# DLRM tower: one more embedding table moved from row gathers to the one-hot matmul path, with the pairing, row-copy and timeline constants retuned

A Trainium2 kernel in raw Bass, reviewed for correctness before it was run.

## The reference

~~~python
import numpy as np
import jax
import jax.numpy as jnp
def _softmax(x, axis=-1):
    return jax.nn.softmax(x, axis=axis)
def _gelu(x):
    return jax.nn.gelu(x, approximate=True)
def _silu(x):
    return jax.nn.silu(x)
def _sigmoid(x):
    return jax.nn.sigmoid(x)
def _layernorm(x, axis=-1, eps=1e-05):
    m = jnp.mean(x, axis=axis, keepdims=True)
    v = jnp.var(x, axis=axis, keepdims=True)
    return (x - m) / jnp.sqrt(v + eps)
def _scatter_add(tgt, idx, src, axis=0):
    return tgt.at[idx].add(src)
def _segment_sum(src, seg, n):
    return jax.ops.segment_sum(src, seg, n)
kernel_name = 'mk_dlrm_tower_d1_rec_r8_766735'
def setup_inputs(seed: int=0):
    np.random.seed(seed)
    _w = jnp.asarray
    def _rec_inputs():
        import jax
        import jax.numpy as jnp
        _tk = jax.random.key(seed)
        ids = jnp.stack([jax.random.randint(jax.random.fold_in(_tk, 200 + f), (512,), 0, v, jnp.int32) for f, v in enumerate([12500, 125000, 1250, 12500, 1000, 1000, 1000, 12500, 12500, 1250, 12500, 1250, 1000, 1250, 1250, 1250, 1000, 12500, 1250, 12500, 12500, 1250, 1250, 1000, 1250, 1250])], axis=1)
        tbl_0 = 0.05 * jax.random.normal(jax.random.fold_in(_tk, 500 + 0), (12500, 128), jnp.float32)
        tbl_1 = 0.05 * jax.random.normal(jax.random.fold_in(_tk, 500 + 1), (125000, 128), jnp.float32)
        tbl_2 = 0.05 * jax.random.normal(jax.random.fold_in(_tk, 500 + 2), (1250, 128), jnp.float32)
        tbl_3 = 0.05 * jax.random.normal(jax.random.fold_in(_tk, 500 + 3), (12500, 128), jnp.float32)
        tbl_4 = 0.05 * jax.random.normal(jax.random.fold_in(_tk, 500 + 4), (1000, 128), jnp.float32)
        tbl_5 = 0.05 * jax.random.normal(jax.random.fold_in(_tk, 500 + 5), (1000, 128), jnp.float32)
        tbl_6 = 0.05 * jax.random.normal(jax.random.fold_in(_tk, 500 + 6), (1000, 128), jnp.float32)
        tbl_7 = 0.05 * jax.random.normal(jax.random.fold_in(_tk, 500 + 7), (12500, 128), jnp.float32)
        tbl_8 = 0.05 * jax.random.normal(jax.random.fold_in(_tk, 500 + 8), (12500, 128), jnp.float32)
        tbl_9 = 0.05 * jax.random.normal(jax.random.fold_in(_tk, 500 + 9), (1250, 128), jnp.float32)
        tbl_10 = 0.05 * jax.random.normal(jax.random.fold_in(_tk, 500 + 10), (12500, 128), jnp.float32)
        tbl_11 = 0.05 * jax.random.normal(jax.random.fold_in(_tk, 500 + 11), (1250, 128), jnp.float32)
        tbl_12 = 0.05 * jax.random.normal(jax.random.fold_in(_tk, 500 + 12), (1000, 128), jnp.float32)
        tbl_13 = 0.05 * jax.random.normal(jax.random.fold_in(_tk, 500 + 13), (1250, 128), jnp.float32)
        tbl_14 = 0.05 * jax.random.normal(jax.random.fold_in(_tk, 500 + 14), (1250, 128), jnp.float32)
        tbl_15 = 0.05 * jax.random.normal(jax.random.fold_in(_tk, 500 + 15), (1250, 128), jnp.float32)
        tbl_16 = 0.05 * jax.random.normal(jax.random.fold_in(_tk, 500 + 16), (1000, 128), jnp.float32)
        tbl_17 = 0.05 * jax.random.normal(jax.random.fold_in(_tk, 500 + 17), (12500, 128), jnp.float32)
        tbl_18 = 0.05 * jax.random.normal(jax.random.fold_in(_tk, 500 + 18), (1250, 128), jnp.float32)
        tbl_19 = 0.05 * jax.random.normal(jax.random.fold_in(_tk, 500 + 19), (12500, 128), jnp.float32)
        tbl_20 = 0.05 * jax.random.normal(jax.random.fold_in(_tk, 500 + 20), (12500, 128), jnp.float32)
        tbl_21 = 0.05 * jax.random.normal(jax.random.fold_in(_tk, 500 + 21), (1250, 128), jnp.float32)
        tbl_22 = 0.05 * jax.random.normal(jax.random.fold_in(_tk, 500 + 22), (1250, 128), jnp.float32)
        tbl_23 = 0.05 * jax.random.normal(jax.random.fold_in(_tk, 500 + 23), (1000, 128), jnp.float32)
        tbl_24 = 0.05 * jax.random.normal(jax.random.fold_in(_tk, 500 + 24), (1250, 128), jnp.float32)
        tbl_25 = 0.05 * jax.random.normal(jax.random.fold_in(_tk, 500 + 25), (1250, 128), jnp.float32)
        _rk = jax.random.fold_in(_tk, 7)
        r_dense = -0.000520686 + 1.00062 * jax.random.normal(jax.random.fold_in(_rk, 101), (512, 128), jnp.float32)
        W_top1 = 0.0456912 * jax.random.normal(jax.random.fold_in(_tk, 801), (479, 512), jnp.float32)
        W_top2 = 0.0441942 * jax.random.normal(jax.random.fold_in(_tk, 802), (512, 256), jnp.float32)
        W_top3 = 0.0625 * jax.random.normal(jax.random.fold_in(_tk, 803), (256, 1), jnp.float32)
        b_top1 = jnp.zeros((512,), jnp.float32)
        b_top2 = jnp.zeros((256,), jnp.float32)
        return (r_dense, ids, tbl_0, tbl_1, tbl_2, tbl_3, tbl_4, tbl_5, tbl_6, tbl_7, tbl_8, tbl_9, tbl_10, tbl_11, tbl_12, tbl_13, tbl_14, tbl_15, tbl_16, tbl_17, tbl_18, tbl_19, tbl_20, tbl_21, tbl_22, tbl_23, tbl_24, tbl_25, W_top1, b_top1, W_top2, b_top2, W_top3)
    r_dense, ids, tbl_0, tbl_1, tbl_2, tbl_3, tbl_4, tbl_5, tbl_6, tbl_7, tbl_8, tbl_9, tbl_10, tbl_11, tbl_12, tbl_13, tbl_14, tbl_15, tbl_16, tbl_17, tbl_18, tbl_19, tbl_20, tbl_21, tbl_22, tbl_23, tbl_24, tbl_25, W_top1, b_top1, W_top2, b_top2, W_top3 = _rec_inputs()
    def _L0_rec_setup():
        import jax, jax.numpy as jnp
        import numpy as np
        B, NUM_EMBS, D = (2048, 26, 128)
        key = jax.random.key(seed)
        k1, k2 = jax.random.split(key)
        dense = jax.random.normal(k1, (B, D), dtype=jnp.float32)
        embs = jax.random.normal(k2, (B, NUM_EMBS, D), dtype=jnp.float32)
        return {'dense': dense, 'embs': embs}
    _L0_rec_all = _L0_rec_setup()
    _L0_rec_in = {k: v for k, v in _L0_rec_all.items() if k in ()}
    del _L0_rec_all
    return {'r_dense': r_dense, 'ids': ids, 'tbl_0': tbl_0, 'tbl_1': tbl_1, 'tbl_2': tbl_2, 'tbl_3': tbl_3, 'tbl_4': tbl_4, 'tbl_5': tbl_5, 'tbl_6': tbl_6, 'tbl_7': tbl_7, 'tbl_8': tbl_8, 'tbl_9': tbl_9, 'tbl_10': tbl_10, 'tbl_11': tbl_11, 'tbl_12': tbl_12, 'tbl_13': tbl_13, 'tbl_14': tbl_14, 'tbl_15': tbl_15, 'tbl_16': tbl_16, 'tbl_17': tbl_17, 'tbl_18': tbl_18, 'tbl_19': tbl_19, 'tbl_20': tbl_20, 'tbl_21': tbl_21, 'tbl_22': tbl_22, 'tbl_23': tbl_23, 'tbl_24': tbl_24, 'tbl_25': tbl_25, 'W_top1': W_top1, 'b_top1': b_top1, 'W_top2': W_top2, 'b_top2': b_top2, 'W_top3': W_top3}
def reference(r_dense, ids, tbl_0, tbl_1, tbl_2, tbl_3, tbl_4, tbl_5, tbl_6, tbl_7, tbl_8, tbl_9, tbl_10, tbl_11, tbl_12, tbl_13, tbl_14, tbl_15, tbl_16, tbl_17, tbl_18, tbl_19, tbl_20, tbl_21, tbl_22, tbl_23, tbl_24, tbl_25, W_top1, b_top1, W_top2, b_top2, W_top3):
    import jax
    import jax.numpy as jnp
    def _L0_rec_ref(dense, embs):
        import jax, jax.numpy as jnp
        import numpy as np
        B, NUM_EMBS, D = (2048, 26, 128)
        T = jnp.concatenate([dense[:, None, :], embs], axis=1)
        N = T.shape[1]
        Z = jnp.einsum('bnd,bmd->bnm', T, T)
        iu0, iu1 = jnp.triu_indices(N, k=1)
        return Z[:, iu0, iu1]
    e = jnp.stack([tbl_0[ids[:, 0]], tbl_1[ids[:, 1]], tbl_2[ids[:, 2]], tbl_3[ids[:, 3]], tbl_4[ids[:, 4]], tbl_5[ids[:, 5]], tbl_6[ids[:, 6]], tbl_7[ids[:, 7]], tbl_8[ids[:, 8]], tbl_9[ids[:, 9]], tbl_10[ids[:, 10]], tbl_11[ids[:, 11]], tbl_12[ids[:, 12]], tbl_13[ids[:, 13]], tbl_14[ids[:, 14]], tbl_15[ids[:, 15]], tbl_16[ids[:, 16]], tbl_17[ids[:, 17]], tbl_18[ids[:, 18]], tbl_19[ids[:, 19]], tbl_20[ids[:, 20]], tbl_21[ids[:, 21]], tbl_22[ids[:, 22]], tbl_23[ids[:, 23]], tbl_24[ids[:, 24]], tbl_25[ids[:, 25]]], axis=1)
    z = _L0_rec_ref(r_dense, e)
    z = z.reshape(z.shape[0], -1)
    h = jnp.concatenate([z, r_dense], axis=1)
    h = jnp.maximum(h @ W_top1 + b_top1, 0.0)
    h = jnp.maximum(h @ W_top2 + b_top2, 0.0)
    y = h @ W_top3
    return y
_drawn_inputs = setup_inputs
def setup_inputs(seed=0):
    import zlib
    import numpy as np
    out = dict(_drawn_inputs(seed))
    spreads = {'b_top1': (0.0, 0.1), 'b_top2': (0.0, 0.1)}
    factors = {}
    for name, (base, spread) in spreads.items():
        noise = np.random.default_rng([zlib.crc32(name.encode()), seed]).standard_normal(out[name].shape)
        drawn = base * np.exp(spread * noise) if base else spread * noise
        out[name] = jnp.asarray(drawn.astype(out[name].dtype))
    for name, factor in factors.items():
        out[name] = (out[name] * factor).astype(out[name].dtype)
    return out
~~~

## The kernel before

This version passed the check below.

~~~python
from contextlib import ExitStack
import concourse.bass as bass
from concourse import mybir
P = 128
BATCH = 512
TILES = BATCH // P
D = 128
SIZES = [12500, 125000, 1250, 12500, 1000, 1000, 1000, 12500, 12500, 1250, 12500, 1250, 1000, 1250, 1250, 1250, 1000,
         12500, 1250, 12500, 12500, 1250, 1250, 1000, 1250, 1250]
FIELDS = len(SIZES)
PLACES = FIELDS + 1
PAD = 32
SAMPLES = 4
H1 = 512
H2 = 256
ONEHOT = [4, 5, 6, 12, 16, 2, 9, 11, 13, 14, 15, 18, 21]
K_OH = len(ONEHOT)
OH_ROWS = P
OH_CHUNKS = [-(-SIZES[f] // OH_ROWS) for f in ONEHOT]
KINDS = sorted(set(OH_CHUNKS))
MOST = max(OH_CHUNKS)
TABLES = 5
VECTOR_ROWS = [(2, 1), (2, 3), (3, 1), (3, 3)]
IDS = 6
HEADED = 2
HEAD = 3
PARTS = 3
HOTS = 8
SINGLES = 3
GROUP = 4
CHUNKS_PER_ROW = 3
CHUNKS_BEHIND = 14
GATHER_AFTER = {41: ("gram", 4)}
ACT_EVERY = 5
ACT_TABLES = [4, 6, 7, 8, 9, 10, 11, 12]
DENSE_AFTER = 5
COPIED_AFTER = 8
ROWS_AFTER = {4: [(0, 0)], 5: [(0, 1)], 6: [(0, 2)], 7: [(0, 3)], 8: [(1, 0)], 9: [(1, 1)], 10: [(1, 2)], 11: [(1, 3)]}
GATHERED = [f for f in range(FIELDS) if f not in ONEHOT]
PLACE_FIELDS = ONEHOT + GATHERED
FIRST = 1 + K_OH
ROW_TILES = TILES
LOOKUP_BANKS = 6
GROUPS = [(a, min(4, PLACES - a)) for a in range(FIRST, PLACES, 4)]
CHUNKS = 3
QUADS = P // PAD
LOW = FIELDS - QUADS * CHUNKS
SMALL = LOW - QUADS * CHUNKS
HIGH_ROWS = [LOW + CHUNKS * (g + 1) for g in range(QUADS)]
LOW_ROWS = [LOW - CHUNKS * g for g in range(QUADS)]
LOW_AT = [PAD - n for n in LOW_ROWS]
SMALL_AT = [PAD * (QUADS - SMALL + n) + HIGH_ROWS[QUADS - SMALL + n] for n in range(SMALL)]
MOVES = QUADS + SMALL
SCALAR_MOVES = 2
SHARED_MOVES = 3
PIECES = H2 // P
BLOCKS = H1 // P
BIAS_AT = PAD + HIGH_ROWS[1]
HALVES = 2
COUPLE = 2
COUPLED = PAD + FIELDS
GRAM_BANKS = 4
BANK = 512
QH = P // SAMPLES // HALVES
ACT_SAMPLES = 2
WARM_UP = 19
LOW_PARTS = {(i, 5 if i < SINGLES else 4 if OH_CHUNKS[i] == 8 else 6): (i + 1, 0, OH_CHUNKS[i + 1])
             for i in range(1, K_OH - 1)}
LOW_PARTS.update({(0, 0): (0, 0, HEAD), (0, 4): (0, HEAD, OH_CHUNKS[0]), (0, 5): (1, 0, HEAD),
                  (1, 1): (1, HEAD, OH_CHUNKS[1])})
def timeline():
    steps = []
    for i in range(K_OH):
        steps.append(("onehot", 0, i))
        steps += [("rows", t, g) for t, g in ROWS_AFTER.get(i, [])]
    steps += [("burst", 0, 0), ("gram", 0, 0), ("rows", 2, 0), ("rows", 2, 1), ("burst", 0, 1), ("gram", 0, 1),
              ("rows", 2, 2), ("dense", 0, 0), ("burst", 1, 0), ("gram", 1, 0), ("rows", 2, 3), ("burst", 1, 1),
              ("gram", 1, 1), ("layer1", 0, 0), ("layer1", 0, 1), ("rows", 3, 0), ("layer2", 0, 0), ("dense", 1, 0),
              ("layer1", 1, 0), ("layer1", 1, 1), ("rows", 3, 1), ("layer2", 1, 0), ("burst", 2, 0), ("gram", 2, 0),
              ("rows", 3, 2), ("burst", 2, 1), ("gram", 2, 1), ("rows", 3, 3), ("dense", 2, 0), ("burst", 3, 0),
              ("gram", 3, 0), ("burst", 3, 1), ("gram", 3, 1), ("layer1", 2, 0), ("layer1", 2, 1), ("dense", 3, 0),
              ("layer2", 2, 0), ("layer1", 3, 0), ("layer2", 3, 0), ("turn", 0, 0), ("layer3", 3, 0)]
    return steps
STEPS = timeline()
def banks_filled(step):
    return sum(kind == "rows" for kind, _, _ in STEPS[:STEPS.index(step) + 1])
def rows_copied(n, vector):
    made = [(t, g) for kind, t, g in STEPS if kind == "rows"][:n]
    return sum((step in VECTOR_ROWS) == vector for step in made)
def first_hot(i):
    return sum(OH_CHUNKS[:i])
def ends_group(k):
    return k % GROUP == GROUP - 1 or k + 1 in [first_hot(i + 1) for i in range(K_OH)]
def groups_used(n):
    return sum(ends_group(k) for k in range(n - 1)) + 1
def chunks_first(j):
    return min(j * CHUNKS_PER_ROW - CHUNKS_BEHIND, first_hot(K_OH))
def split_parts(i, c):
    return i + min(i, HEADED) + (1 if i >= HEADED or c < HEAD else 2)
def by_both(t, u):
    return t == TILES - 1 and u % 2 == 1
def units_ready(t, u):
    if by_both(t, u):
        return u // 2 + 1
    return t + 1 + (u // 2 if t == TILES - 1 else 0)
def pair_of(i):
    return i if i < SINGLES else i - (i - SINGLES) % 2
def field_of(i, c):
    return i if i < SINGLES else pair_of(i) + c % 2
def row_chunk(i, c):
    return c if i < SINGLES else (i - pair_of(i)) * OH_CHUNKS[i] // 2 + c // 2
def looked_up(f):
    return first_hot(f + 1 if f < SINGLES else pair_of(f) + 2)
def ids_slot(f):
    return f if f < SINGLES else (f - SINGLES + IDS - 2) % IDS
def ids_free(f):
    return max(SINGLES - 1, f - IDS + 2)
TABLE_OF = [i for i in range(K_OH) for _ in range(OH_CHUNKS[i])]
HOT_FIRST = [k for k, i in enumerate(TABLE_OF) if i < SINGLES or (k - first_hot(i)) % 2 == 0]
def hot_width(m):
    return 1 if TABLE_OF[HOT_FIRST[m]] < SINGLES else 2
def by_scalar(m):
    i = TABLE_OF[HOT_FIRST[m]]
    if i < SINGLES:
        return m % ACT_EVERY == ACT_EVERY - 1
    return i in ACT_TABLES and HOT_FIRST[m] + 2 == first_hot(i + 1)
def hots_made(m, scalar):
    return sum(by_scalar(x) == scalar for x in range(m + 1))
def dlrm_tower(nc, dense, ids, ids_oh, tbls, small, w1, w2, tail, ends, out):
    f32, f32r, i32 = mybir.dt.float32, mybir.dt.float32r, mybir.dt.int32
    ALU, ACT = mybir.AluOpType, mybir.ActivationFunctionType
    with ExitStack() as ctx:
        def sb(name, shape, dt=f32):
            return ctx.enter_context(nc.sbuf_tensor(name, shape, dt))
        def pb(name, shape):
            return ctx.enter_context(nc.psum_tensor(name, shape, f32))
        def sem(name):
            return ctx.enter_context(nc.semaphore(name))
        idx = sb("idx", [P, TILES, len(GATHERED)], i32)
        dense_t = sb("dense_t", [D, BATCH])
        rows = sb("rows", [P, ROW_TILES, len(GATHERED), D])
        XT = sb("XT", [P, BATCH, PAD])
        Zt = sb("Zt", [P, TILES, CHUNKS, P])
        w1_sb = sb("w1_sb", [P, CHUNKS + 1, H1])
        w2_sb = sb("w2_sb", [P, BLOCKS, H2])
        tail_sb = sb("tail_sb", [P, 2, PIECES])
        ident = sb("ident", [P, P])
        ends_sb = sb("ends_sb", [P, 2, H2])
        y_column = sb("y_column", [P, TILES - 1])
        y = sb("y", [1, P])
        y_rows = sb("y_rows", [TILES - 1, P])
        ids_bc = sb("ids_bc", [OH_ROWS, IDS, BATCH], i32)
        rownum_i = sb("rownum_i", [OH_ROWS, len(KINDS), MOST], i32)
        rownum = sb("rownum", [OH_ROWS, len(KINDS), MOST])
        minus_row = sb("minus_row", [OH_ROWS, len(KINDS), MOST])
        table = sb("table", [OH_ROWS, TABLES, MOST * D])
        t_hi = sb("t_hi", [OH_ROWS, PARTS, MOST * D], f32r)
        t_lo = sb("t_lo", [OH_ROWS, PARTS, MOST * D], f32r)
        hot = sb("hot", [OH_ROWS, HOTS, BATCH], f32r)
        apart = sb("apart", [OH_ROWS, 2, 2 * BATCH])
        Zlow = table.rearrange("p t w -> p (t w)")[0:LOW, 0:2 * LOW * P].rearrange("p (t n b) -> p t n b", t=2, n=LOW)
        past_low = table.rearrange("p t w -> p (t w)")[:, 2 * LOW * P:2 * LOW * P + 2 * H2]
        h2 = past_low[:, 0:H2].rearrange("p (v b) -> p v b", v=PIECES)
        h2_sum_sb = past_low[:, H2:2 * H2]
        h1 = apart[:, :, 0:H1].rearrange("p t (u b) -> p t u b", b=P)
        tp = pb("tp", [P, 2, BATCH])
        work = pb("work", [P, LOOKUP_BANKS, BANK])
        gr = work[:, 0:GRAM_BANKS, :].rearrange("p (h k) (q n) -> p h (k q) n", h=HALVES, n=COUPLE * PAD)
        l2 = work[:, GRAM_BANKS, :]
        l1 = work[:, GRAM_BANKS + 1, :].rearrange("p (u b) -> p u b", b=P)
        idx_in, dense_in, w1_in, w2_in = sem("idx_in"), sem("dense_in"), sem("w1_in"), sem("w2_in")
        ids_in = [sem(f"ids_in{i}") for i in range(K_OH)]
        tail_in = [sem(f"tail_in{i}") for i in range(HEADED)]
        table_in = [sem(f"table_in{i}") for i in range(K_OH)]
        rows_in = [[sem(f"rows_in{t}_{g}") for g in range(len(GROUPS))] for t in range(TILES)]
        low_in = [sem(f"low_in{t}") for t in range(TILES)]
        tail_in_last, ends_in = sem("tail_in_last"), sem("ends_in")
        low_in_pool, y_out = sem("low_in_pool"), sem("y_out")
        ident_zero, ident_ready, xt_ready, zt_ready = (
            sem("ident_zero"), sem("ident_ready"), sem("xt_ready"), sem("zt_ready"))
        iota_ready, rownum_ready = sem("iota_ready"), sem("rownum_ready")
        hi_ready, lo_ready, apart_ready = sem("hi_ready"), sem("lo_ready"), sem("apart_ready")
        hot_dve, hot_act, hot_used = sem("hot_dve"), sem("hot_act"), sem("hot_used")
        lookup_copied, last_copied, dense_copied = sem("lookup_copied"), sem("last_copied"), sem("dense_copied")
        lookup_dve = sem("lookup_dve")
        tp_full, tp_act, tp_dve = sem("tp_full"), sem("tp_act"), sem("tp_dve")
        gram_full, gram_dve, gram_act = sem("gram_full"), sem("gram_dve"), sem("gram_act")
        burst_done = sem("burst_done")
        low_dve, low_act = sem("low_dve"), sem("low_act")
        l1_part, l1_full, h1_ready, l2_full = sem("l1_part"), sem("l1_full"), sem("h1_ready"), sem("l2_full")
        h1_act, h2_act = sem("h1_act"), sem("h2_act")
        h2_sum, h2_ready, l3_full, y_ready = sem("h2_sum"), sem("h2_ready"), sem("l3_full"), sem("y_ready")
        turn_full, rows_ready, last_ready = sem("turn_full"), sem("rows_ready"), sem("last_ready")
        def lookup_bank(i):
            return work[:, (i - K_OH) % LOOKUP_BANKS, :]
        def l1_block(t, u):
            if t < TILES - 1:
                return l1[:, u, :]
            if u < COUPLE:
                return tp[:, u, 0:P]
            return work[:, u - COUPLE, 0:P]
        def l2_block(t, v):
            if t < TILES - 1:
                return l2[:, 0:H2] if t < TILES - 2 else work[:, GRAM_BANKS + 1, 0:H2]
            return work[:, GRAM_BANKS - 1 - v, 0:P]
        l3 = tp[0:1, 0, P:2 * P]
        y_turned = tp[0:TILES - 1, 1, P:2 * P]
        block = ctx.enter_context(nc.Block())
        def low_stars(queue, t, quadrants, moved):
            queue.wait_ge(low_dve, HALVES * (t + 1))
            queue.wait_ge(low_act, HALVES * (t + 1))
            queue.wait_ge(zt_ready, 1)
            for g in quadrants:
                n = LOW_ROWS[g]
                queue.dma_start(Zt[PAD * g + LOW_AT[g]:PAD * (g + 1), t, :, :].rearrange("n c b -> n (c b)"),
                                Zlow[0:n, t % 2, n - CHUNKS:n, :].rearrange("n c b -> n (c b)")).then_inc(moved, 16)
        @block.sync
        def _(sp):
            def table_ids(i):
                n = 1 if i < SINGLES else 2
                if i >= SINGLES + 2:
                    sp.wait_ge(hot_used, groups_used(first_hot(ids_free(i))))
                sp.dma_start(ids_bc[:, ids_slot(i):ids_slot(i) + n, :],
                             ids_oh[i:i + n, :, :].rearrange("f p b -> p f b")).then_inc(ids_in[i], 16)
            sp.dma_start(idx[:], ids.rearrange("p (t f) -> p t f", t=TILES)).then_inc(idx_in, 16)
            table_ids(0)
            for i in range(K_OH):
                n = OH_CHUNKS[i]
                if i >= TABLES:
                    sp.wait_ge(lo_ready, split_parts(i - TABLES, MOST))
                for part, (c0, c1) in enumerate([(0, HEAD), (HEAD, n)] if i < HEADED else [(0, n)]):
                    if i == 0 and part == 0:
                        continue
                    sp.dma_start(table[:, i % TABLES, c0 * D:c1 * D],
                                 small[i][:, c0 * D:c1 * D]).then_inc(table_in[i] if part == 0 else tail_in[i], 16)
                if i > 0 and pair_of(i) == i:
                    table_ids(i)
                if i == DENSE_AFTER:
                    sp.dma_start(dense_t[:], dense).then_inc(dense_in, 16)
            sp.dma_start(w1_sb[:], w1).then_inc(w1_in, 16)
            sp.dma_start(w2_sb[:], w2.rearrange("(j p) k -> p j k", p=P)).then_inc(w2_in, 16)
            sp.dma_start(tail_sb[:], tail).then_inc(tail_in_last, 16)
            sp.dma_start(ends_sb[:], ends.broadcast_to((P, 2 * H2)).rearrange("p (e k) -> p e k", e=2)).then_inc(ends_in, 16)
            for t in range(TILES):
                low_stars(sp, t, range(QUADS - (SHARED_MOVES if t == TILES - 1 else SCALAR_MOVES)), low_in[t])
                for n, at in enumerate(SMALL_AT):
                    sp.dma_start(Zt[at:at + 1, t, n:SMALL, :],
                                 Zlow[n:n + 1, t % 2, n:SMALL, :]).then_inc(low_in[t], 16)
            sp.wait_ge(rows_ready, 1)
            sp.dma_start(out[0:(TILES - 1) * P, :].rearrange("(t p) o -> t (p o)", t=TILES - 1), y_rows[:]).then_inc(y_out, 16)
            sp.wait_ge(last_ready, 1)
            sp.dma_start(out[(TILES - 1) * P:BATCH, :].rearrange("p o -> o p"), y[:]).then_inc(y_out, 16)
            sp.wait_ge(y_out, 16 * 2)
        @block.gpsimd
        def _(pool):
            nc.gpsimd.memset(ident[:], 0.0).then_inc(ident_zero, 1)
            for v, n in enumerate(KINDS):
                nc.gpsimd.iota(rownum_i[:, v, :], pattern=[[1, MOST]], base=0,
                               channel_multiplier=n).then_inc(iota_ready, 1)
            pool.wait_ge(ident_zero, 1)
            nc.gpsimd.affine_select(out=ident[:], in_=ident[:], compare_op=ALU.not_equal, fill=1.0, base=0,
                                    pattern=[[-1, P]], channel_multiplier=1).then_inc(ident_ready, 1)
            nc.gpsimd.memset(Zt[:], 1.0).then_inc(zt_ready, 1)
            def row_turn(j):
                if 0 < chunks_first(j) and chunks_first(j - 1) < first_hot(K_OH):
                    pool.wait_ge(hot_used, groups_used(chunks_first(j)))
                if j in GATHER_AFTER:
                    kind, n = GATHER_AFTER[j]
                    if kind == "burst":
                        pool.wait_ge(burst_done, n)
                    else:
                        pool.wait_ge(gram_full, n)
            pool.wait_ge(idx_in, 16)
            for t in range(TILES):
                for g, (a, n) in enumerate(GROUPS):
                    for place in range(a, a + n):
                        f = PLACE_FIELDS[place - 1]
                        row_turn(t * len(GATHERED) + place - FIRST)
                        nc.gpsimd.indirect_dma_start(
                            rows[:, t, place - FIRST, :], None, tbls[f],
                            bass.IndirectOffsetOnAxis(ap=idx[:, t, place - FIRST:place - FIRST + 1], axis=0)).then_inc(rows_in[t][g], 16)
            low_stars(nc.gpsimd, TILES - 1, range(QUADS - SHARED_MOVES, QUADS), low_in_pool)
        @block.tensor
        def _(pe):
            banks, halves = 0, 0
            def from_dense(t, u):
                nc.tensor.matmul(l1_block(t, u), w1_sb[:, CHUNKS, u * P:(u + 1) * P], dense_t[:, t * P:(t + 1) * P],
                                 start=t == TILES - 1 or u == 0, stop=False)
            def from_pairs(t, u):
                for c in range(CHUNKS):
                    last = nc.tensor.matmul(l1_block(t, u), w1_sb[:, c, u * P:(u + 1) * P],
                                            Zt[:, t, c, :], start=False,
                                            stop=c == CHUNKS - 1 and (t == TILES - 1 or u == BLOCKS - 1))
                return last
            def couples(t, i, half, first, end):
                for q in range(first, end):
                    for s in range(0, SAMPLES, COUPLE):
                        b = t * P + (i * SAMPLES + s) * QH + COUPLE * q
                        last = nc.tensor.matmul(gr[PAD * s:PAD * s + COUPLED, half, q, 0:COUPLE * FIELDS],
                                                XT[:, b:b + COUPLE, :].rearrange("d s n -> d (s n)")[:, 0:COUPLED],
                                                XT[:, b:b + COUPLE, 1:PLACES], start=True, stop=True)
                return last
            def rows_moved(n):
                if rows_copied(n, False):
                    pe.wait_ge(tp_act, rows_copied(n, False))
                if rows_copied(n, True):
                    pe.wait_ge(tp_dve, rows_copied(n, True))
            pe.wait_ge(ident_ready, 1)
            for _ in range(WARM_UP):
                nc.tensor.transpose(l1[:, 0, :], ident[:], ident[:])
            for kind, t, i in STEPS:
                tile = slice(t * P, (t + 1) * P)
                bank = banks % 2
                if kind == "rows":
                    if banks >= 2:
                        rows_moved(banks - 1)
                    banks += 1
                if kind == "rows":
                    a, n = GROUPS[i]
                    pe.wait_ge(rows_in[t][i], 16 * n)
                    for j in range(n):
                        last = nc.tensor.transpose(tp[:, bank, j * P:(j + 1) * P],
                                                   rows[:, t, a + j - FIRST, :], ident[:])
                    last.then_inc(tp_full, 1)
                elif kind == "onehot":
                    n = OH_CHUNKS[i]
                    if i + 1 >= LOOKUP_BANKS and pair_of(i) == i:
                        pe.wait_ge(lookup_copied, i - LOOKUP_BANKS + 2)
                    for c in range(n):
                        k = first_hot(i) + c
                        if c == 0 or (i < HEADED and c == HEAD):
                            pe.wait_ge(hi_ready, split_parts(i, c))
                            pe.wait_ge(lo_ready, split_parts(i, c))
                        if k in HOT_FIRST:
                            m = HOT_FIRST.index(k)
                            pe.wait_ge(hot_act if by_scalar(m) else hot_dve, hots_made(m, by_scalar(m)))
                        bank = lookup_bank(field_of(i, c))
                        nc.tensor.matmul(bank, t_hi[:, i % PARTS, c * D:(c + 1) * D], hot[:, k % HOTS, :],
                                         start=row_chunk(i, c) == 0, stop=False)
                        last = nc.tensor.matmul(bank, t_lo[:, i % PARTS, c * D:(c + 1) * D],
                                                hot[:, k % HOTS, :], start=False, stop=row_chunk(i, c) == n - 1)
                        if ends_group(k):
                            last.then_inc(hot_used, 1)
                elif kind == "burst":
                    rows_moved(banks_filled(("rows", t, len(GROUPS) - 1)))
                    if halves == 0:
                        pe.wait_ge(lookup_copied, K_OH - 2)
                        pe.wait_ge(last_copied, 1)
                        pe.wait_ge(lookup_dve, 1)
                        pe.wait_ge(dense_copied, 1)
                        pe.wait_ge(xt_ready, 1)
                    if halves >= HALVES:
                        pe.wait_ge(gram_dve, halves - HALVES + 1)
                        pe.wait_ge(gram_act, halves - HALVES + 1)
                    couples(t, i, halves % HALVES, 0, QH // 2).then_inc(burst_done, 1)
                elif kind == "gram":
                    couples(t, i, halves % HALVES, QH // 2, QH).then_inc(gram_full, 1)
                    halves += 1
                elif kind == "dense":
                    if t == 0:
                        pe.wait_ge(lookup_copied, K_OH - 1)
                        pe.wait_ge(lookup_dve, 2)
                        pe.wait_ge(w1_in, 16)
                        pe.wait_ge(dense_in, 16)
                    elif t < TILES - 1:
                        pe.wait_ge(h1_ready, t)
                    else:
                        pe.wait_ge(gram_dve, HALVES * TILES - 1)
                        pe.wait_ge(gram_act, HALVES * TILES - 1)
                        rows_moved(banks)
                    for u in range(BLOCKS):
                        from_dense(t, u)
                elif kind == "layer1" and t == TILES - 1:
                    pe.wait_ge(gram_dve, HALVES * TILES)
                    pe.wait_ge(gram_act, HALVES * TILES)
                    pe.wait_ge(low_in[t], 16 * (MOVES - SHARED_MOVES))
                    pe.wait_ge(low_in_pool, 16 * SHARED_MOVES)
                    for u in range(BLOCKS):
                        from_pairs(t, u).then_inc(l1_full, 1)
                elif kind == "layer1":
                    if i == 0:
                        pe.wait_ge(gram_dve, HALVES * (t + 1))
                        pe.wait_ge(gram_act, HALVES * (t + 1))
                        pe.wait_ge(low_in[t], 16 * MOVES)
                    for u in range(i * BLOCKS // 2, (i + 1) * BLOCKS // 2):
                        last = from_pairs(t, u)
                    last.then_inc(l1_part, 1)
                elif kind == "layer2" and t < TILES - 1:
                    if t == 0:
                        pe.wait_ge(w2_in, 16)
                    elif t == 1:
                        pe.wait_ge(y_ready, 1)
                    pe.wait_ge(h1_ready, t + 1)
                    for u in range(BLOCKS):
                        last = nc.tensor.matmul(l2_block(t, 0), h1[:, t % 2, u, :], w2_sb[:, u, :], start=u == 0,
                                                stop=u == BLOCKS - 1)
                    last.then_inc(l2_full, 1)
                elif kind == "layer2":
                    for v in range(PIECES):
                        for u in range(BLOCKS):
                            if by_both(t, u):
                                pe.wait_ge(h1_act, units_ready(t, u))
                            else:
                                pe.wait_ge(h1_ready, units_ready(t, u))
                            last = nc.tensor.matmul(l2_block(t, v), w2_sb[:, u, v * P:(v + 1) * P],
                                                    h1[:, t % 2, u, :], start=u == 0, stop=u == BLOCKS - 1)
                        last.then_inc(l2_full, 1)
                elif kind == "layer3":
                    for v in range(PIECES):
                        if v == 0:
                            pe.wait_ge(h2_ready, 1)
                        else:
                            pe.wait_ge(h2_act, 1)
                        last = nc.tensor.matmul(l3, tail_sb[:, 1, v:v + 1], h2[:, v, :], start=v == 0,
                                                stop=v == PIECES - 1)
                    last.then_inc(l3_full, 1)
                elif kind == "turn":
                    pe.wait_ge(y_ready, TILES - 1)
                    nc.tensor.transpose(y_turned, y_column[:], ident[:]).then_inc(turn_full, 1)
        def column(s):
            return s % COUPLE * FIELDS
        def copy_low(copy, t, h, half, s):
            first = h * SAMPLES * QH + s // COUPLE * COUPLE * QH + s % COUPLE
            end = first + COUPLE * QH - 1
            return copy(Zlow[:, t % 2, :, first:end:COUPLE],
                        gr[PAD * s:PAD * s + LOW, half, :, column(s):column(s) + LOW].rearrange("n q m -> n m q"))
        def copy_high(copy, t, h, half, s):
            first = h * SAMPLES * QH + s // COUPLE * COUPLE * QH + s % COUPLE
            end = first + COUPLE * QH - 1
            for g, n in enumerate(HIGH_ROWS):
                last = copy(Zt[PAD * g:PAD * g + n, t, :, first:end:COUPLE],
                            gr[PAD * s:PAD * s + n, half, :, column(s) + n - CHUNKS:column(s) + n].rearrange("n q c -> n c q"))
            return last
        def copy_rows(copy, t, g):
            a, n = GROUPS[g]
            bank = (banks_filled(("rows", t, g)) - 1) % 2
            return copy(XT[:, t * P:(t + 1) * P, a:a + n],
                        tp[:, bank, 0:n * P].rearrange("p (n b) -> p b n", n=n))
        @block.scalar
        def _(act):
            halves = 0
            def high_part(i, c0, c1):
                act.wait_ge(tail_in[i] if i < HEADED and c0 else table_in[i], 16)
                if i >= PARTS:
                    act.wait_ge(hot_used, groups_used(first_hot(i - PARTS + 1)))
                nc.scalar.copy(t_hi[:, i % PARTS, c0 * D:c1 * D],
                               table[:, i % TABLES, c0 * D:c1 * D]).then_inc(hi_ready, 1)
            mine = [m for m in range(len(HOT_FIRST)) if by_scalar(m)]
            def mine_in(i):
                return [m for m in mine if TABLE_OF[HOT_FIRST[m]] == i]
            def distance(j):
                k, n = HOT_FIRST[mine[j]], hot_width(mine[j])
                i = TABLE_OF[k]
                f = field_of(i, 0)
                act.wait_ge(ids_in[f], 16)
                act.wait_ge(rownum_ready, 2)
                if j >= 2:
                    act.wait_ge(hot_act, j - 1)
                c = row_chunk(i, k - first_hot(i))
                nc.scalar.activation(apart[:, j % 2, 0:n * BATCH].rearrange("p (f b) -> p f b", f=n),
                                     ids_bc[:, ids_slot(f):ids_slot(f) + n, :], ACT.Abs,
                                     bias=minus_row[:, KINDS.index(OH_CHUNKS[i]), c:c + 1]).then_inc(apart_ready, 1)
            def one_hot(m):
                j = mine.index(m)
                k, n = HOT_FIRST[m], hot_width(m)
                act.wait_ge(apart_ready, j + 1)
                if k >= HOTS:
                    act.wait_ge(hot_used, groups_used(k + n - HOTS))
                nc.scalar.activation(hot[:, k % HOTS:k % HOTS + n, :],
                                     apart[:, j % 2, 0:n * BATCH].rearrange("p (f b) -> p f b", f=n), ACT.Relu, bias=1.0,
                                     scale=-1.0).then_inc(hot_act, 1)
                if 0 < j < len(mine) - 1:
                    distance(j + 1)
            def copy_lookups(f):
                act.wait_ge(hot_used, groups_used(looked_up(f)))
                if f == K_OH - 1:
                    nc.scalar.copy(XT[:, 0:P, 1 + f], lookup_bank(f)[:, 0:P]).then_inc(last_copied, 1)
                    nc.scalar.copy(XT[:, P:BATCH, 1 + f], lookup_bank(f)[:, P:BATCH]).then_inc(lookup_copied, 1)
                else:
                    nc.scalar.copy(XT[:, :, 1 + f], lookup_bank(f)).then_inc(lookup_copied, 1)
            nc.scalar.dma_start(table[:, 0, 0:HEAD * D], small[0][:, 0:HEAD * D]).then_inc(table_in[0], 16)
            high_part(0, 0, HEAD)
            distance(0)
            high_part(0, HEAD, OH_CHUNKS[0])
            one_hot(mine_in(0)[0])
            high_part(1, 0, HEAD)
            distance(1)
            high_part(1, HEAD, OH_CHUNKS[1])
            for kind, t, i in STEPS:
                if kind == "onehot":
                    rest = mine_in(i)[1:]
                    if rest and i < HEADED:
                        one_hot(rest[0])
                    if i + 1 < SINGLES:
                        one_hot(mine_in(i + 1)[0])
                    if i + 2 < K_OH:
                        high_part(i + 2, 0, OH_CHUNKS[i + 2])
                    if i >= SINGLES:
                        for m in mine_in(i):
                            one_hot(m)
                    if 0 < i <= SINGLES:
                        copy_lookups(i - 1)
                    elif i > SINGLES + 1:
                        copy_lookups(i - 2)
                    if i == K_OH - 1:
                        copy_lookups(i)
                elif kind == "gram":
                    if halves == 0:
                        act.wait_ge(zt_ready, 1)
                    if i == 0 and t >= 2:
                        act.wait_ge(low_in[t - 2], 16 * MOVES)
                    act.wait_ge(gram_full, halves + 1)
                    first, second = range(SAMPLES - ACT_SAMPLES, SAMPLES)
                    copy_low(nc.scalar.copy, t, i, halves % HALVES, first)
                    copy_low(nc.scalar.copy, t, i, halves % HALVES, second).then_inc(low_act, 1)
                    if t == TILES - 1 and i == 1:
                        copy_high(nc.scalar.copy, t, 0, (halves - 1) % HALVES, second).then_inc(gram_act, 1)
                    copy_high(nc.scalar.copy, t, i, halves % HALVES, first)
                    if t < TILES - 1 or i == 1:
                        copy_high(nc.scalar.copy, t, i, halves % HALVES, second).then_inc(gram_act, 1)
                    if t < TILES - 1 and i == 1:
                        low_stars(nc.scalar, t, range(QUADS - SCALAR_MOVES, QUADS), low_in[t])
                    halves += 1
                elif kind == "rows" and (t, i) not in VECTOR_ROWS:
                    act.wait_ge(tp_full, banks_filled((kind, t, i)))
                    copy_rows(nc.scalar.copy, t, i).then_inc(tp_act, 1)
                elif kind == "layer1" and t == TILES - 1:
                    act.wait_ge(l2_full, t - 1)
                    for u in range(1, BLOCKS, 2):
                        act.wait_ge(l1_full, 1 + u)
                        nc.scalar.activation(h1[:, t % 2, u, :], l1_block(t, u), ACT.Relu).then_inc(h1_act, 1)
                elif kind == "layer2" and t == TILES - 1:
                    act.wait_ge(tail_in_last, 16)
                    act.wait_ge(l2_full, t + PIECES)
                    nc.scalar.activation(h2[:, 1, :], l2_block(t, 1), ACT.Relu,
                                         bias=tail_sb[:, 0, 1:2]).then_inc(h2_act, 1)
        @block.vector
        def _(dve):
            halves = 0
            nc.vector.memset(XT[:, :, PLACES:PAD], 0.0).then_inc(xt_ready, 1)
            dve.wait_ge(iota_ready, len(KINDS))
            nc.vector.tensor_copy(rownum[:], rownum_i[:]).then_inc(rownum_ready, 1)
            nc.vector.tensor_scalar(minus_row[:], rownum_i[:], -1.0, None, ALU.mult).then_inc(rownum_ready, 1)
            dve.wait_ge(rownum_ready, 2)
            def low_part(i, c0, c1):
                dve.wait_ge(hi_ready, split_parts(i, c0))
                if i >= PARTS:
                    dve.wait_ge(hot_used, groups_used(first_hot(i - PARTS + 1)))
                nc.vector.tensor_tensor(t_lo[:, i % PARTS, c0 * D:c1 * D], table[:, i % TABLES, c0 * D:c1 * D],
                                        t_hi[:, i % PARTS, c0 * D:c1 * D].bitcast(f32),
                                        ALU.subtract).then_inc(lo_ready, 1)
            def end_tile(t):
                if t == 0:
                    dve.wait_ge(ends_in, 16)
                else:
                    dve.wait_ge(y_ready, t)
                dve.wait_ge(l2_full, t + 1)
                nc.vector.tensor_tensor(h2_sum_sb[:], l2_block(t, 0), ends_sb[:, 0, :], ALU.add).then_inc(h2_sum, 1)
                dve.wait_ge(h2_sum, t + 1)
                nc.vector.scalar_tensor_tensor(out=h2_sum_sb[:], in0=h2_sum_sb[:], scalar=0.0, in1=ends_sb[:, 1, :],
                                               op0=ALU.max, op1=ALU.mult,
                                               accum_out=y_column[:, t:t + 1]).then_inc(y_ready, 1)
            low_part(*LOW_PARTS[0, 0])
            for kind, t, i in STEPS:
                if kind == "onehot":
                    f = field_of(i, 0)
                    dve.wait_ge(ids_in[f], 16)
                    n = 1 if i < SINGLES else 2
                    for c in range(0, OH_CHUNKS[i], n):
                        if (i, c) in LOW_PARTS and i + c:
                            low_part(*LOW_PARTS[i, c])
                        k = first_hot(i) + c
                        if not by_scalar(HOT_FIRST.index(k)):
                            if k >= HOTS:
                                dve.wait_ge(hot_used, groups_used(k + n - HOTS))
                            v, at = KINDS.index(OH_CHUNKS[i]), row_chunk(i, c)
                            nc.vector.tensor_scalar(hot[:, k % HOTS:k % HOTS + n, :], ids_bc[:, ids_slot(f):ids_slot(f) + n, :],
                                                    rownum[:, v, at:at + 1], None,
                                                    ALU.is_equal).then_inc(hot_dve, 1)
                    if i == K_OH - 1:
                        dve.wait_ge(hot_used, groups_used(looked_up(i - 1)))
                        nc.vector.tensor_copy(XT[:, 0:P, i], lookup_bank(i - 1)[:, 0:P]).then_inc(lookup_dve, 1)
                        nc.vector.tensor_copy(XT[:, P:BATCH, i], lookup_bank(i - 1)[:, P:BATCH]).then_inc(lookup_dve, 1)
                    if i == COPIED_AFTER:
                        dve.wait_ge(dense_in, 16)
                        nc.vector.tensor_copy(XT[:, :, 0], dense_t[:]).then_inc(dense_copied, 1)
                elif kind == "rows" and (t, i) in VECTOR_ROWS:
                    dve.wait_ge(tp_full, banks_filled((kind, t, i)))
                    copy_rows(nc.vector.tensor_copy, t, i).then_inc(tp_dve, 1)
                elif kind == "gram":
                    if halves == 0:
                        dve.wait_ge(zt_ready, 1)
                    if i == 0 and t >= 2:
                        dve.wait_ge(low_in[t - 2], 16 * MOVES)
                    dve.wait_ge(gram_full, halves + 1)
                    first, second = range(SAMPLES - ACT_SAMPLES)
                    copy_low(nc.vector.tensor_copy, t, i, halves % HALVES, first)
                    copy_low(nc.vector.tensor_copy, t, i, halves % HALVES, second).then_inc(low_dve, 1)
                    if t == TILES - 1 and i == 1:
                        copy_high(nc.vector.tensor_copy, t, 0, (halves - 1) % HALVES, second).then_inc(gram_dve, 1)
                    copy_high(nc.vector.tensor_copy, t, i, halves % HALVES, first)
                    if t < TILES - 1 or i == 1:
                        copy_high(nc.vector.tensor_copy, t, i, halves % HALVES, second).then_inc(gram_dve, 1)
                    halves += 1
                elif kind == "layer1" and i == (1 if t < TILES - 1 else 0):
                    if t >= 2:
                        dve.wait_ge(l2_full, t - 1)
                    if t < TILES - 1:
                        dve.wait_ge(l1_part, 2 * (t + 1))
                        nc.vector.tensor_scalar(h1[:, t % 2, :, :], l1[:], 0.0, None, ALU.max).then_inc(h1_ready, 1)
                    else:
                        for u in range(0, BLOCKS, 2):
                            dve.wait_ge(l1_full, 1 + u)
                            nc.vector.tensor_scalar(h1[:, t % 2, u, :], l1_block(t, u), 0.0, None,
                                                    ALU.max).then_inc(h1_ready, 1)
                            if u == 0:
                                end_tile(TILES - 2)
                elif kind == "layer2" and t < TILES - 2:
                    end_tile(t)
                elif kind == "layer2" and t == TILES - 1:
                    dve.wait_ge(tail_in_last, 16)
                    dve.wait_ge(l2_full, t + 1)
                    nc.vector.tensor_scalar(h2[:, 0, :], l2_block(t, 0), tail_sb[:, 0, 0:1], 0.0,
                                            ALU.add, ALU.max).then_inc(h2_ready, 1)
                elif kind == "layer3":
                    dve.wait_ge(l3_full, 1)
                    nc.vector.tensor_copy(y[:], l3).then_inc(last_ready, 1)
                elif kind == "turn":
                    dve.wait_ge(turn_full, 1)
                    nc.vector.tensor_copy(y_rows[:], y_turned).then_inc(rows_ready, 1)
def kernel(**inputs):
    import numpy as np
    import concourse.bacc as bacc
    from concourse import mybir as mb
    from concourse.bass_utils import run_bass_kernel_spmd as run
    nc = bacc.Bacc("TRN2", target_bir_lowering=False, num_devices=1)
    place_of = {0: 0, **{f + 1: 1 + i for i, f in enumerate(PLACE_FIELDS)}}
    top1 = np.asarray(inputs["W_top1"])
    w1 = np.zeros((P, CHUNKS + 1, H1), top1.dtype)
    pairs = [sorted((place_of[n], place_of[m])) for n in range(PLACES) for m in range(n + 1, PLACES)]
    for row, (n, m) in enumerate(pairs):
        if m > LOW:
            g, c = divmod(m - LOW - 1, CHUNKS)
            w1[PAD * g + n, c] = top1[row]
        elif m > SMALL:
            g, c = divmod(m - SMALL - 1, CHUNKS)
            g = QUADS - 1 - g
            w1[PAD * g + LOW_AT[g] + n, c] = top1[row]
        else:
            w1[SMALL_AT[n], m - 1] = top1[row]
    w1[BIAS_AT, CHUNKS - 1] = np.asarray(inputs["b_top1"])
    w1[:, CHUNKS] = top1[len(pairs):]
    ids = np.asarray(inputs["ids"])
    arrays = {"dense": np.asarray(inputs["r_dense"]).T, "ids": ids[:, GATHERED].reshape(TILES, P, -1).transpose(1, 0, 2).reshape(P, -1), "ids_oh": np.broadcast_to(ids[:, ONEHOT].T[:, None, :], (K_OH, OH_ROWS, BATCH)), "w1": w1, "w2": inputs["W_top2"],
              "tail": np.stack([np.asarray(inputs["b_top2"]).reshape(PIECES, P).T,
                                np.asarray(inputs["W_top3"]).reshape(PIECES, P).T], axis=1),
              "ends": np.concatenate([np.asarray(inputs["b_top2"]).reshape(1, H2),
                                      np.asarray(inputs["W_top3"]).reshape(1, H2)], axis=1)}
    arrays.update({f"tbl_{f}": inputs[f"tbl_{f}"] for f in GATHERED})
    chunks = []
    for i, f in enumerate(ONEHOT):
        padded = np.zeros((OH_ROWS * OH_CHUNKS[i], D), np.asarray(inputs[f"tbl_{f}"]).dtype)
        padded[:SIZES[f]] = np.asarray(inputs[f"tbl_{f}"])
        chunks.append(padded.reshape(OH_ROWS, OH_CHUNKS[i], D))
    for i, n in enumerate(OH_CHUNKS):
        if i < SINGLES:
            table = chunks[i]
        else:
            f = pair_of(i)
            part = slice((i - f) * n // 2, (i - f + 1) * n // 2)
            table = np.stack([chunks[f][:, part], chunks[f + 1][:, part]], axis=2)
        arrays[f"small_{i}"] = table.reshape(OH_ROWS, n * D)
    arrays = {n: np.ascontiguousarray(a) for n, a in arrays.items()}
    aps = {n: nc.dram_tensor(n, a.shape, mb.dt.from_np(a.dtype), kind="ExternalInput").ap() for n, a in arrays.items()}
    out = nc.dram_tensor("y_out_dram", (BATCH, 1), mb.dt.float32, kind="ExternalOutput").ap()
    dlrm_tower(nc, aps["dense"], aps["ids"], aps["ids_oh"], {f: aps[f"tbl_{f}"] for f in GATHERED},
               [aps[f"small_{i}"] for i in range(K_OH)], aps["w1"], aps["w2"], aps["tail"], aps["ends"], out)
    r = run(nc, [arrays], core_ids=[0])
    return r.results[0]["y_out_dram"]
~~~

## The change

The change moves field 23 (1000 rows, 8 chunks) from the indirect gathers to the one-hot lookup. This gives 14 looked-up tables and 12 gathered fields, so each batch tile has three full groups of four gathered rows instead of three plus a remainder of one. With an even table count, `SINGLES` drops to 2, so tables 2 to 13 run as six pairs that share one wide one-hot. `ROWS_AFTER`, `VECTOR_ROWS`, `ACT_TABLES`, `GATHER_AFTER` and the tail of the timeline are adjusted to the new counts, which cuts gather descriptors and row transposes.

~~~diff
--- before.py
+++ after.py
@@ -12,31 +12,31 @@
 PAD = 32
 SAMPLES = 4
 H1 = 512
 H2 = 256
-ONEHOT = [4, 5, 6, 12, 16, 2, 9, 11, 13, 14, 15, 18, 21]
+ONEHOT = [4, 5, 6, 12, 16, 23, 2, 9, 11, 13, 14, 15, 18, 21]
 K_OH = len(ONEHOT)
 OH_ROWS = P
 OH_CHUNKS = [-(-SIZES[f] // OH_ROWS) for f in ONEHOT]
 KINDS = sorted(set(OH_CHUNKS))
 MOST = max(OH_CHUNKS)
 TABLES = 5
-VECTOR_ROWS = [(2, 1), (2, 3), (3, 1), (3, 3)]
+VECTOR_ROWS = [(2, 1), (3, 1)]
 IDS = 6
 HEADED = 2
 HEAD = 3
 PARTS = 3
 HOTS = 8
-SINGLES = 3
+SINGLES = 2
 GROUP = 4
 CHUNKS_PER_ROW = 3
 CHUNKS_BEHIND = 14
-GATHER_AFTER = {41: ("gram", 4)}
+GATHER_AFTER = {46: ("gram", 4)}
 ACT_EVERY = 5
-ACT_TABLES = [4, 6, 7, 8, 9, 10, 11, 12]
+ACT_TABLES = [3, 5, 6, 7, 8, 9, 10, 11, 12, 13]
 DENSE_AFTER = 5
 COPIED_AFTER = 8
-ROWS_AFTER = {4: [(0, 0)], 5: [(0, 1)], 6: [(0, 2)], 7: [(0, 3)], 8: [(1, 0)], 9: [(1, 1)], 10: [(1, 2)], 11: [(1, 3)]}
+ROWS_AFTER = {4: [(0, 0)], 5: [(0, 1)], 6: [(0, 2)], 7: [(1, 0)], 8: [(1, 1)], 9: [(1, 2)], 11: [(2, 0)]}
 GATHERED = [f for f in range(FIELDS) if f not in ONEHOT]
 PLACE_FIELDS = ONEHOT + GATHERED
 FIRST = 1 + K_OH
 ROW_TILES = TILES
@@ -72,13 +72,13 @@
     steps = []
     for i in range(K_OH):
         steps.append(("onehot", 0, i))
         steps += [("rows", t, g) for t, g in ROWS_AFTER.get(i, [])]
-    steps += [("burst", 0, 0), ("gram", 0, 0), ("rows", 2, 0), ("rows", 2, 1), ("burst", 0, 1), ("gram", 0, 1),
-              ("rows", 2, 2), ("dense", 0, 0), ("burst", 1, 0), ("gram", 1, 0), ("rows", 2, 3), ("burst", 1, 1),
+    steps += [("burst", 0, 0), ("gram", 0, 0), ("rows", 2, 1), ("burst", 0, 1), ("gram", 0, 1),
+              ("rows", 2, 2), ("dense", 0, 0), ("burst", 1, 0), ("gram", 1, 0), ("burst", 1, 1),
               ("gram", 1, 1), ("layer1", 0, 0), ("layer1", 0, 1), ("rows", 3, 0), ("layer2", 0, 0), ("dense", 1, 0),
               ("layer1", 1, 0), ("layer1", 1, 1), ("rows", 3, 1), ("layer2", 1, 0), ("burst", 2, 0), ("gram", 2, 0),
-              ("rows", 3, 2), ("burst", 2, 1), ("gram", 2, 1), ("rows", 3, 3), ("dense", 2, 0), ("burst", 3, 0),
+              ("rows", 3, 2), ("burst", 2, 1), ("gram", 2, 1), ("dense", 2, 0), ("burst", 3, 0),
               ("gram", 3, 0), ("burst", 3, 1), ("gram", 3, 1), ("layer1", 2, 0), ("layer1", 2, 1), ("dense", 3, 0),
               ("layer2", 2, 0), ("layer1", 3, 0), ("layer2", 3, 0), ("turn", 0, 0), ("layer3", 3, 0)]
     return steps
 STEPS = timeline()
~~~

## The check

The check is the build for the chip, then a run in the instruction-level simulator with its race detector on. The run must end, and the outputs must be finite and agree with the reference within bounds. The ways it can end:

A. it passes
B. a data race: two accesses to the same memory (SBUF, PSUM or DRAM) that nothing orders, a PSUM bank conflict among them
C. a semaphore race: a wait that different increments can meet, or an increment or clear that is not ordered with a wait and can change what the wait sees
D. deadlock or hang: instructions wait on each other for ever, whether the build finds the cycle, the simulator stops, or the run times out
E. NaN or inf turns up in an output or on the way
F. wrong values: finite, but they differ from the reference by more than the check allows
G. a read of memory that was never written or still holds another tile's data, or an access out of bounds
H. the build refuses the kernel: no space, an operand or instruction that the hardware rules do not allow, or a check of the builder such as low-precision accumulation
I. the chip stops the program with an error

## The review, before the run

New constants: `OH_CHUNKS = [8]*6 + [10]*8`, 128 chunks, with `first_hot` = 0, 8, 16, 24, 32, 40, 48, 58, … The pairs are (2,3), (4,5), … (12,13), each of equal chunk count. `FIRST = 15` and `GROUPS = (15,4),(19,4),(23,4)`.

**Id slots (`ids_bc`), the least trusted place.** `ids_slot` gives tables 0 and 1 slots 0 and 1. Pair 2 gets 4,5; pair 4 gets 0,1; pair 6 gets 2,3; pair 8 gets 4,5; pair 10 gets 0,1; pair 12 gets 2,3.

- SP protects reuse with `sp.wait_ge(hot_used, groups_used(first_hot(ids_free(i))))`, where `ids_free(f) = max(SINGLES - 1, f - IDS + 2)`.
- Previously the first reuse was f=5: max(2, 1) = 2, so tables 0 and 1 were consumed before slots 0,1 were overwritten.
- Now the first reuse is f=4: max(1, 0) = 1. The wait is `groups_used(first_hot(1)) = groups_used(8) = 2`, which means chunks 0..7, table 0 only. The DMA still writes `ids_bc[:, 0:2, :]`, and slot 1 holds table 1's ids.
- Table 1 owns chunks 8..15. DVE's compare for k=12 waits `groups_used(12+1-8) = groups_used(5) = 2`, the same value that releases the DMA. The compares at k=12, 13 and 15 read slot 1 with nothing ordering them against the overwrite. A `low_part` for table 2 before k=13 delays them further.
- ACT has the same exposure: `distance(2)` for m=14 reads slot 1 after `one_hot(9)`, which waits only `hot_used >= 1`.
- No other SP wait covers this. The `lo_ready` wait starts at `i >= TABLES` (5), and this load is issued at i=4. `ids_in[4]` only tells later readers that the data landed.
- Later loads are right: f=6 waits for two tables, f=8 for four, f=10 for six, f=12 for eight.

This is an unordered DMA write against VectorE and ScalarE reads. If the timing overlaps, table 1's one-hots would also use field 5's ids.

**Lookup banks: safe.** `(i-14)%6` puts pair (6,7) on banks 4,5 after fields 0,1, with `lookup_copied >= 2`. Pairs 8, 10 and 12 wait 4, 6 and 8. ACT copies 0 and 1 at steps 1 and 2, then i-2 from step 4, then field 13. DVE copies field 12. The total is 13 = `K_OH-1`, matching the dense wait; the burst waits 12 plus `last_copied` and `lookup_dve`.

**Split parts: safe.** Every `LOW_PARTS` key is visited: (1,5) in the single loop, (2..5, 4) and (6..12, 6) in steps of two. `lo_ready` and `hi_ready` advance in `split_parts` order.

**`hot` slots: safe.** All `first_hot` values are even, so two-wide slots never cross slot 8. DVE and ACT wait `groups_used(k + n - HOTS)`.

**ACT one-hots: safe apart from the id read.** `mine` is m=4, 9, 14, then the last pair of tables 3 and 5..13. `distance(j)` waits `hot_act >= j-1`, which protects the two `apart` halves.

**Rows: safe.** Twelve row steps occur once each, and `banks_filled` and `rows_copied` derive from `STEPS`. Each `rows_in` gets 64 against `16 * n` = 64.

**Deadlock: none found.** Rows (2,0) need gathers up to j=27, waiting on 67 chunks, while table 11 ends at 108. Gather 46 waits `gram_full >= 4`, reached before rows (3,2) is consumed.

**Build and layout: safe.** `rows` shrinks, and the other large buffers do not depend on the table count. Two table semaphores are added and four row semaphores removed. `place_of` permutes `w1` for the new order. Numerics are unchanged.

Chances: A 4%, B 89%, C 1%, D 2%, E 0.5%, F 2%, G 0.5%, H 0.5%, I 0.5%.

Forecast: B

## The result

The version failed with a data race.

~~~text
RaceCondition: Single-core race (core 0)
WRITE(ids_bc) without proper synchronization with prior op READ(ids_bc) which is DVE instruction #17, but this WRITE is only synchronized with DVE instructions through #13. The current op is SDMA packets on HWDGE queue of SP (qSPDynamicHW) engines 0,1,2,3,4,5,6,7,8,9,10,11,12,13,14,15 (#10 on engine 0).
Prior Instruction I-1526 : DVE TensorScalarPtr wait:S[hot_used]>=1 out=[dt.float32r@hot_set+1536:[[4096, 128], [1, 512]]] in=[dt.int32@ids_bc_set+512:[[3072, 128], [1, 512]], dt.float32@rownum_set+3:[[20, 128], [1, 1]]] op0=AluOpType.is_equal reverse0=False op1=AluOpType.bypass reverse1=False apply_transpose=False is_tensor_scalar_addr=False is_scalar_tensor_tensor=False is_tensor_tensor_scan=False negate_second_output=False  update:S[hot_dve]++1
Current Instruction I-63 :  SP DMACopy wait:S[hot_used]>=2 out=[dt.int32@ids_bc_set:[[3072, 128], [512, 2], [1, 512]]] in=[dt.int32@ids_oh_set+262144:[[512, 128], [65536, 2], [1, 512]]] queue=qSPDynamicHW mode=Copy oob_is_err=True cce_op=AluOpType.bypass single_packet=False ant_dge_precooked=True  update:S[ids_in4]+=16
~~~

## The repair

A later version passed the same check. Against the failing version:

~~~diff
--- before.py
+++ after.py
@@ -114,7 +114,7 @@
 def ids_slot(f):
     return f if f < SINGLES else (f - SINGLES + IDS - 2) % IDS
 def ids_free(f):
-    return max(SINGLES - 1, f - IDS + 2)
+    return max(2, f - IDS + 2)
 TABLE_OF = [i for i in range(K_OH) for _ in range(OH_CHUNKS[i])]
 HOT_FIRST = [k for k, i in enumerate(TABLE_OF) if i < SINGLES or (k - first_hot(i)) % 2 == 0]
 def hot_width(m):
~~~

## Why

**The lines.** SP loads the ids of each table pair into a two-slot window of `ids_bc`. From the second pair on, it first waits `sp.wait_ge(hot_used, groups_used(first_hot(ids_free(i))))`. `ids_free` must return how many leading tables have to be fully looked up before those slots are free. Its floor was `max(SINGLES - 1, f - IDS + 2)`.

**Before the change.** With `SINGLES = 3`, the first guarded load was f=5, into slots 0 and 1. `ids_free(5) = max(2, 1) = 2`, so tables 0 and 1, the owners of those slots, were finished. The floor of 2 was right because two slots are overwritten; `SINGLES - 1` merely equalled it.

**After the change.** With `SINGLES = 2` the first guarded load is f=4, and `ids_slot(4) = (4 - 2 + 4) % 6 = 0`. It writes slots 0 and 1 again, but `ids_free(4) = max(1, 0) = 1`. The wait is `groups_used(first_hot(1)) = groups_used(8) = 2`, which covers chunks 0 to 7, table 0 only. Slot 1 still holds table 1's ids, needed for chunks 8 to 15.

**Matching the message.** The write waits `S[hot_used]>=2`, starts at `ids_bc_set`, covers two rows of 512, and reads `ids_oh_set+262144`. That offset is 4 × 128 × 512, so this is the load for tables 4 and 5, confirmed by `ids_in4`. The prior read takes `ids_bc_set+512` (slot 1), `rownum_set+3` and `hot_set+1536` (hot slot 3). That is chunk k=11, c=3 of table 1, whose own wait is `groups_used(4) = 1`, as printed.

Counting the VectorE instructions from 1:
- the memset and two row-number instructions are #1 to #3, and the first `low_part` is #4;
- k=0 to 3 are #5 to #8, and two `low_part` calls are #9 and #10;
- k=5, 6 and 7 are #11 to #13 (k=4 is ScalarE's);
- k=8 is #14, a `low_part` is #15, k=10 is #16 and k=11 is #17.

`hot_used >= 2` comes from the matmul of chunk 7, which had waited for VectorE's k=7. Hence "synchronized with DVE instructions through #13", while the read is #17. The compares at k=8, 10, 12, 13 and 15 and ScalarE's `distance(1)` and `distance(2)` read the same slot and are equally uncovered.

**The repair.** `max(2, f - IDS + 2)` makes `ids_free(4) = 2`, so the wait becomes `groups_used(16) = 4`. The fourth increment follows chunk 15's matmuls. PE reaches them only after the `hot_dve` and `hot_act` counts for all of table 1, so every compare and every ScalarE distance on slot 1 has finished. This is a real ordering edge, and so a cure. The later loads f=6, 8, 10 and 12 give 2, 4, 6 and 8 under both versions. The repair is this single line; nothing else changed, and the version passed.

**Not settled.** In the reported pair the read came before the write. The run does not show whether any compare would have read the new ids.

## On a chip

It could do harm on a chip: nothing orders the DMA against table 1's VectorE and ScalarE reads of slot 1, and the Trainium skill's "Trainium Architecture — The Big Picture" says engines synchronize only through semaphores and calls unsynchronised concurrent access to the same memory a real hazard. If the load for tables 4 and 5 landed before table 1's last compares, the one-hots of those compares would be built from the ids of table 5, giving finite wrong rows. Whether the timing lets that happen is not shown.

## The review in hindsight

The review was right in letter and cause. The deciding step was evaluating the floor for the new first reuse, "max(1, 0) = 1", and setting it against the two-slot write `ids_bc[:, 0:2, :]`; that gave the exact wait the tool printed. Checking the later reuses one by one isolated f=4.

One detail is incomplete and one is loosely worded. Its list of exposed compares, "k=12, 13 and 15", is incomplete. The tool named k=11, and k=8 and 10 are exposed too: their waits are `groups_used` of 1, 3 and 4, all 1, and the DMA's count of 2 implies VectorE's compares only through k=7, so nothing in their waits or the DMA's orders them. On ScalarE it likewise named `distance(2)` but not `distance(1)`.

"would also use field 5's ids" uses "field" for a table position, as the code's `field_of` does. Read as a field number it misleads: table 1 is itself field 5, and slot 1 would receive table position 5, which is field 23.

## What to carry to other kernels

When a constant that counts one thing also serves as a bound in a slot-reuse formula, re-evaluate the formula for the first reuse after changing the constant. Here `SINGLES - 1` equalled the number of overwritten slots only while `SINGLES` was 3. For each reload of a shared buffer, write down every slot it covers, the last reader of each slot on each engine, and whether the awaited count implies that all of those readers have finished. A wait that covers the owner of the first slot need not cover the owner of the second.
